# Reordering the task list around the aggregation phase, splitting the router-logit step in two, and moving the second layernorm's sqrt and scaling into the aggregation task

A Trainium2 kernel in raw Bass, reviewed for correctness before it was run.

## The reference

~~~python
import numpy as np
import jax
import jax.numpy as jnp
def _softmax(x, axis=-1):
    return jax.nn.softmax(x, axis=axis)
def _gelu(x):
    return jax.nn.gelu(x, approximate=True)
def _silu(x):
    return jax.nn.silu(x)
def _sigmoid(x):
    return jax.nn.sigmoid(x)
def _layernorm(x, axis=-1, eps=1e-05):
    m = jnp.mean(x, axis=axis, keepdims=True)
    v = jnp.var(x, axis=axis, keepdims=True)
    return (x - m) / jnp.sqrt(v + eps)
def _scatter_add(tgt, idx, src, axis=0):
    return tgt.at[idx].add(src)
def _segment_sum(src, seg, n):
    return jax.ops.segment_sum(src, seg, n)
kernel_name = 'mk_gps_d1_gnn_r32_078129'
def setup_inputs(seed: int=0):
    np.random.seed(seed)
    _w = jnp.asarray
    def _rec_inputs():
        import jax
        import jax.numpy as jnp
        _gk = jax.random.key(seed)
        x = -6.415e-05 + 1 * jax.random.normal(jax.random.fold_in(_gk, 1), (625, 512), jnp.float32)
        _s = jax.random.randint(jax.random.fold_in(_gk, 2), (5000,), 0, 625, jnp.int32)
        _d = jax.random.randint(jax.random.fold_in(_gk, 3), (5000,), 0, 625, jnp.int32)
        _loop = jnp.arange(625, dtype=jnp.int32)
        src = jnp.concatenate([_s, _d, _loop])
        dst = jnp.concatenate([_d, _s, _loop])
        _o = jnp.argsort(dst, stable=True)
        src = src[_o]
        dst = dst[_o]
        edge_type_3 = jax.random.randint(jax.random.fold_in(_gk, 12), (10625,), 0, 3, jnp.int32)
        node_type_3 = jax.random.randint(jax.random.fold_in(_gk, 13), (625,), 0, 3, jnp.int32)
        return (x, src, dst, edge_type_3, node_type_3)
    x, src, dst, edge_type_3, node_type_3 = _rec_inputs()
    def _L0_gnn_setup():
        import jax, jax.numpy as jnp
        import numpy as np
        N_NODES = 625
        N_EDGES = 150000
        D_IN = 512
        D_OUT = 512
        N_REL = 3
        N_NT = 3
        key = jax.random.key(seed)
        ks = jax.random.split(key, 8)
        x = jax.random.normal(ks[0], (N_NODES, D_IN), dtype=jnp.float32)
        W_rel = jax.random.normal(ks[1], (N_REL, D_IN, D_OUT), dtype=jnp.float32) * 0.02
        b_rel = jnp.zeros((N_REL, D_OUT), dtype=jnp.float32)
        W_self = jax.random.normal(ks[2], (N_NT, D_IN, D_OUT), dtype=jnp.float32) * 0.02
        b_self = jnp.zeros((N_NT, D_OUT), dtype=jnp.float32)
        edge_src = jax.random.randint(ks[3], (N_EDGES,), 0, N_NODES, dtype=jnp.int32)
        edge_dst = jax.random.randint(ks[4], (N_EDGES,), 0, N_NODES, dtype=jnp.int32)
        edge_type = jax.random.randint(ks[5], (N_EDGES,), 0, N_REL, dtype=jnp.int32)
        node_type = jax.random.randint(ks[6], (N_NODES,), 0, N_NT, dtype=jnp.int32)
        return {'x': x, 'W_rel': W_rel, 'b_rel': b_rel, 'W_self': W_self, 'b_self': b_self, 'edge_src': edge_src, 'edge_dst': edge_dst, 'edge_type': edge_type, 'node_type': node_type}
    _L0_gnn_all = _L0_gnn_setup()
    _L0_gnn_in = {k: v for k, v in _L0_gnn_all.items() if k in ('W_rel', 'b_rel', 'W_self', 'b_self')}
    del _L0_gnn_all
    def _L0_mix_setup():
        import jax, jax.numpy as jnp
        import numpy as np
        DIM = 512
        HEADS = 8
        def _reference_tuple_inner(x, Wqkv, temperature, Wproj, bproj):
            B, N, C = x.shape
            H = temperature.shape[0]
            D = C // H
            qkv = (x @ Wqkv.T).reshape(B, N, 3, H, D).transpose(2, 0, 3, 1, 4)
            q, k, v = (qkv[0], qkv[1], qkv[2])
            q = jax.nn.relu(q)
            k = jax.nn.relu(k)
            ksum = k.sum(axis=2)
            denom = jnp.clip(jnp.einsum('bhnd,bhd->bhn', q, ksum), 100.0)[..., None]
            attn = jnp.einsum('bhnd,bhne->bhde', k, v) * temperature
            attn1 = jnp.einsum('bhnd,bhde->bhne', q, attn)
            out = attn1 / denom
            y = out.transpose(0, 2, 1, 3).reshape(B, N, C) @ Wproj.T + bproj
            return (y, attn1)
        key = jax.random.key(seed)
        k1, k2, k3, k4 = jax.random.split(key, 4)
        head_dim = DIM // HEADS
        scale = head_dim ** (-0.5)
        x = jax.random.normal(k1, (4, 128, DIM), dtype=jnp.float32)
        Wqkv = jax.random.normal(k2, (3 * DIM, DIM), dtype=jnp.float32) * DIM ** (-0.5)
        temperature = jnp.ones((HEADS, 1, 1), dtype=jnp.float32) * scale
        Wproj = jax.random.normal(k3, (DIM, DIM), dtype=jnp.float32) * DIM ** (-0.5)
        bproj = jnp.zeros((DIM,), dtype=jnp.float32)
        return {'x': x, 'Wqkv': Wqkv, 'temperature': temperature, 'Wproj': Wproj, 'bproj': bproj}
    _L0_mix_all = _L0_mix_setup()
    _L0_mix_in = {k: v for k, v in _L0_mix_all.items() if k in ('Wqkv', 'temperature', 'Wproj', 'bproj')}
    del _L0_mix_all
    def _L0_ffn_setup():
        import jax, jax.numpy as jnp
        import numpy as np
        CAPACITY_FACTOR = 1.2
        key = jax.random.key(seed)
        k1, k2, k3 = jax.random.split(key, 3)
        B, S, D, E = (8, 128, 512, 16)
        x = jax.random.normal(k1, (B, S, D), dtype=jnp.float32)
        switch_w = jax.random.normal(k2, (E, D), dtype=jnp.float32) * 0.02
        switch_b = jnp.zeros((E,), dtype=jnp.float32)
        expert_w = jax.random.normal(k3, (E, D, D), dtype=jnp.float32) * 0.02
        expert_b = jnp.zeros((E, D), dtype=jnp.float32)
        return {'x': x, 'switch_w': switch_w, 'switch_b': switch_b, 'expert_w': expert_w, 'expert_b': expert_b}
    _L0_ffn_all = _L0_ffn_setup()
    _L0_ffn_in = {k: v for k, v in _L0_ffn_all.items() if k in ('switch_w', 'switch_b', 'expert_w', 'expert_b')}
    del _L0_ffn_all
    return {'x': x, 'src': src, 'dst': dst, 'edge_type_3': edge_type_3, 'node_type_3': node_type_3, 'L0_gnn_W_rel': _L0_gnn_in['W_rel'], 'L0_gnn_b_rel': _L0_gnn_in['b_rel'], 'L0_gnn_W_self': _L0_gnn_in['W_self'], 'L0_gnn_b_self': _L0_gnn_in['b_self'], 'L0_mix_Wqkv': _L0_mix_in['Wqkv'], 'L0_mix_temperature': _L0_mix_in['temperature'], 'L0_mix_Wproj': _L0_mix_in['Wproj'], 'L0_mix_bproj': _L0_mix_in['bproj'], 'L0_ffn_switch_w': _L0_ffn_in['switch_w'], 'L0_ffn_switch_b': _L0_ffn_in['switch_b'], 'L0_ffn_expert_w': _L0_ffn_in['expert_w'], 'L0_ffn_expert_b': _L0_ffn_in['expert_b']}
def reference(x, src, dst, edge_type_3, node_type_3, L0_gnn_W_rel, L0_gnn_b_rel, L0_gnn_W_self, L0_gnn_b_self, L0_mix_Wqkv, L0_mix_temperature, L0_mix_Wproj, L0_mix_bproj, L0_ffn_switch_w, L0_ffn_switch_b, L0_ffn_expert_w, L0_ffn_expert_b):
    import jax
    import jax.numpy as jnp
    def _L0_gnn_ref(x, W_rel, b_rel, W_self, b_self, edge_src, edge_dst, edge_type, node_type):
        import jax, jax.numpy as jnp
        import numpy as np
        N_NODES = 625
        N_EDGES = 150000
        D_IN = 512
        D_OUT = 512
        N_REL = 3
        N_NT = 3
        xr = jnp.einsum('nd,rde->rne', x, W_rel)
        msg = xr[edge_type, edge_src] + b_rel[edge_type]
        agg = jax.ops.segment_sum(msg, edge_dst, num_segments=N_NODES)
        xs = jnp.einsum('nd,tde->tne', x, W_self)
        h_self = xs[node_type, jnp.arange(N_NODES)] + b_self[node_type]
        return jax.nn.relu(h_self + agg)
    def _L0_mix_ref(x, Wqkv, temperature, Wproj, bproj):
        import jax, jax.numpy as jnp
        import numpy as np
        DIM = 512
        HEADS = 8
        def _reference_tuple_inner(x, Wqkv, temperature, Wproj, bproj):
            B, N, C = x.shape
            H = temperature.shape[0]
            D = C // H
            qkv = (x @ Wqkv.T).reshape(B, N, 3, H, D).transpose(2, 0, 3, 1, 4)
            q, k, v = (qkv[0], qkv[1], qkv[2])
            q = jax.nn.relu(q)
            k = jax.nn.relu(k)
            ksum = k.sum(axis=2)
            denom = jnp.clip(jnp.einsum('bhnd,bhd->bhn', q, ksum), 100.0)[..., None]
            attn = jnp.einsum('bhnd,bhne->bhde', k, v) * temperature
            attn1 = jnp.einsum('bhnd,bhde->bhne', q, attn)
            out = attn1 / denom
            y = out.transpose(0, 2, 1, 3).reshape(B, N, C) @ Wproj.T + bproj
            return (y, attn1)
        return _reference_tuple_inner(x, Wqkv, temperature, Wproj, bproj)[0]
    def _L0_ffn_ref(x, switch_w, switch_b, expert_w, expert_b):
        import jax, jax.numpy as jnp
        import numpy as np
        CAPACITY_FACTOR = 1.2
        B, S, D = x.shape
        E = switch_w.shape[0]
        N = B * S
        xf = x.reshape(N, D)
        logits = xf @ switch_w.T + switch_b
        probs = jax.nn.softmax(logits, axis=-1)
        route_probs = jnp.max(probs, axis=-1)
        routes = jnp.argmax(probs, axis=-1)
        oh = jax.nn.one_hot(routes, E, dtype=jnp.int32)
        pos = jnp.take_along_axis(jnp.cumsum(oh, axis=0), routes[:, None], axis=1)[:, 0] - 1
        capacity = int(CAPACITY_FACTOR * N / E)
        keep = pos < capacity
        buf = jnp.zeros((E, capacity, D), dtype=xf.dtype).at[routes, pos].set(xf)
        y = jnp.einsum('ecd,efd->ecf', buf, expert_w) + expert_b[:, None, :]
        gathered = y[routes, jnp.minimum(pos, capacity - 1)]
        out = jnp.where(keep[:, None], gathered, xf) * route_probs[:, None]
        return out.reshape(B, S, D)
    xn = _layernorm(x, axis=-1)
    x = x + _L0_gnn_ref(xn, L0_gnn_W_rel, L0_gnn_b_rel, L0_gnn_W_self, L0_gnn_b_self, src, dst, edge_type_3, node_type_3) + _L0_mix_ref(xn[None], L0_mix_Wqkv, L0_mix_temperature, L0_mix_Wproj, L0_mix_bproj)[0]
    x = x + _L0_ffn_ref(_layernorm(x, axis=-1)[None], L0_ffn_switch_w, L0_ffn_switch_b, L0_ffn_expert_w, L0_ffn_expert_b)[0]
    return x
_drawn_inputs = setup_inputs
def setup_inputs(seed=0):
    import zlib
    import numpy as np
    out = dict(_drawn_inputs(seed))
    spreads = {'L0_gnn_b_rel': (0.0, 0.1),
     'L0_gnn_b_self': (0.0, 0.1),
     'L0_mix_temperature': (0.125, 0.6),
     'L0_mix_bproj': (0.0, 0.1),
     'L0_ffn_switch_b': (0.0, 0.289),
     'L0_ffn_expert_b': (0.0, 0.752)}
    factors = {'L0_mix_Wqkv': 8.0, 'L0_mix_Wproj': 8.0}
    for name, (base, spread) in spreads.items():
        noise = np.random.default_rng([zlib.crc32(name.encode()), seed]).standard_normal(out[name].shape)
        drawn = base * np.exp(spread * noise) if base else spread * noise
        out[name] = jnp.asarray(drawn.astype(out[name].dtype))
    for name, factor in factors.items():
        out[name] = (out[name] * factor).astype(out[name].dtype)
    return out
~~~

## The kernel before

This version passed the check below.

Parts that the change does not touch are left out, as marked.

~~~python
import concourse.bass as bass
from concourse import mybir
from contextlib import ExitStack
def gps_layer_kernel(
    nc: bass.Bass,
    x: bass.AP,
    src: bass.AP,
    dst: bass.AP,
    edge_type: bass.AP,
    node_type: bass.AP,
    W_rel: bass.AP,
    b_rel: bass.AP,
    W_self: bass.AP,
    b_self: bass.AP,
    Wqkv: bass.AP,
    temperature: bass.AP,
    Wproj: bass.AP,
    bproj: bass.AP,
    switch_w: bass.AP,
    switch_b: bass.AP,
    expert_w: bass.AP,
    expert_b: bass.AP,
    out: bass.AP,
):
    F32, F16, I32, U32 = mybir.dt.float32, mybir.dt.float16, mybir.dt.int32, mybir.dt.uint32
    ALU = mybir.AluOpType
    ACT = mybir.ActivationFunctionType
    AX = mybir.AxisListType
    P = 128
    N, D = x.shape
    NE = src.shape[0]
    R = W_rel.shape[0]
    NTY = W_self.shape[0]
    H = temperature.shape[0]
    DH = D // H
    EX = switch_w.shape[0]
    CAP = int(1.2 * N / EX)
    NT = (N + P - 1) // P
    TAIL = N - (NT - 1) * P
    NP = NT * P
    KC = D // P
    HP = D // P
    EPS = 1e-5
    WS = 256.0
    RS = 1.0 / WS
    WIN = 32
    NW = NP // WIN
    WT = NW // NT
    J = 5
    GE = J * P
    NG = -(-NE // GE)
    NG += NG % 2
    EPAD = NG * GE
    EC = 85
    EP = NE // EC
    assert EP * EC == NE and EP <= P and NE + GE <= EPAD
    NOKEY = 5000.0
    CS = 48
    HALF = 64
    NBT = EX // 2
    OOB = 100000.0
    ctx = ExitStack()
    with ctx:
        def sb(name, shape, dt):
            return ctx.enter_context(nc.sbuf_tensor(name, shape, dt))
        def sem(name):
            return ctx.enter_context(nc.semaphore(name))
        NSTAGE, NSPLIT = 3, 4
# ... lines 69 to 119 left out
        swT = sb("swT", [P, KC, EX], F32)
        cnt = sb("cnt", [P, NW], F32)
        lim = sb("lim", [1, NW + 4], F32)
        num = sb("num", [1, NW], F32)
        limi = sb("limi", [1, NW + 1], I32)
        wkeys = sb("wkeys", [P, NW, 2, J], F32)
        gkeys = sb("gkeys", [P, 2, NG, J], F32)
        nt_i = sb("nt_i", [P, NT], I32)
        nmask = sb("nmask", [P, NTY, NT], F32)
        stats = sb("stats", [P, NT, 6], F32)
        mv = sb("mv", [P, NT, 2], F32)
        sd = sb("sd", [P, 4, NT], F32)
        den = sb("den", [P, 2, NT, H], F32)
        lg = sb("lg", [P, 4, NT, EX], F32)
        oh16 = sb("oh16", [P, NT, EX], F16)
        rt = sb("rt", [P, 12, NT], F32)
        slots = sb("slots", [P, 3, NT], I32)
        tbank = [ctx.enter_context(nc.psum_tensor(f"tbank{i}", [P, KC, P], F32)) for i in range(3)]
        mbank = [ctx.enter_context(nc.psum_tensor(f"mbank{i}", [P, D], F32)) for i in range(3)]
        abank = [ctx.enter_context(nc.psum_tensor(f"abank{i}", [P, D], F32)) for i in range(2)]
        key_dram = nc.dram_tensor("key_scratch", (2, EPAD), F32, kind="Internal").ap()
        buf_dram = nc.dram_tensor("buf_scratch", (EX * CS, D), F32, kind="Internal").ap()
        y_dram = nc.dram_tensor("y_scratch", (EX * CS, D), F32, kind="Internal").ap()
        EXPERTS = [f"e{e}" for e in range(EX)]
        MATS = ["k", "v", "q", "r0", "p", "r1", "r2", "s0", "s1", "s2"] + EXPERTS
        def turns(m):
            return [("turn", m, kc) for kc in range(KC)]
        def directs(m):
            return [("direct", m, h) for h in range(2)]
        def tiles(kind, *rest):
            return [(kind, *rest, t) for t in range(NT)]
        def weave(main, between):
            done, mixed = 0, []
            for i, task in enumerate(main):
                upto = -(-len(between) * (i + 1) // len(main))
                mixed += [task] + between[done:upto]
                done = upto
            return mixed
        def expert(e):
            return [("ex", e, kc) for kc in range(KC)]
        AHEAD = 8
        TASKS = turns("k") + tiles("x") + weave(tiles("mm", "k"), turns("v"))
        TASKS += weave(tiles("mm", "v"), turns("q") + [("bias",)])
        TASKS += [("kv",), ("ks",)]
        TASKS += weave(tiles("mm", "q"), directs("r0") + [("edge",)] + turns("p"))
        TASKS += weave(tiles("mm", "r0"), tiles("den") + directs("r1"))
        TASKS += weave(tiles("mm", "r1"), tiles("qt") + [("lim",)] + directs("r2"))
        TASKS += [("p", g) for g in range(HP)]
        TASKS += weave(tiles("y"), directs("s0"))
        TASKS += weave(tiles("mm", "r2"), directs("s1") + directs("s2") + [("sw",)])
        TASKS += [("ab",)]
        TASKS += [("agg", 0)] + turns("e0") + [("agg", 1)] + turns("e1") + [("lx", 0), ("agg", 2)] + turns("e2")
        TASKS += [("lx", 1), ("agg", 3)] + turns("e3") + [("lx", 2), ("agg", 4)] + turns("e4")[0:2] + [("lx", 3)]
        TASKS += turns("e4")[2:4] + [("lx", 4)] + turns("e5")[0:2] + [("cum",), ("route",)]
        TASKS += turns("e5")[2:4] + turns("e6") + turns("e7")
        TASKS += [("bt", 0)]
        for e in range(EX):
            if e % 2 == 0 and e // 2 + 1 < NBT:
                TASKS += [("bt", e // 2 + 1)]
            TASKS += weave(expert(e), turns(f"e{e + AHEAD}") if e + AHEAD < EX else [])
        class Ring:
            def __init__(self, banks, name):
                self.banks, self.readers, self.first = banks, [], {}
                self.filled, self.act, self.dve = sem(name + "_filled"), sem(name + "_act"), sem(name + "_dve")
            def add(self, task, readers):
                self.first[task] = len(self.readers)
                self.readers.append(readers)
            def bank(self, task):
                return self.banks[self.first[task] % len(self.banks)]
            def count(self, u, reader):
                return sum(reader in r for r in self.readers[:u + 1])
            def wait_filled(self, eng, task):
                eng.wait_ge(self.filled, self.first[task] + 1)
            def wait_act(self, eng, task):
                eng.wait_ge(self.act, self.count(self.first[task], "A"))
            def wait_free(self, eng, task):
# ... lines 196 to 200 left out
            def wait_use(self, eng, u):
                if "D" in self.readers[u]:
                    eng.wait_ge(self.dve, self.count(u, "D"))
                else:
                    eng.wait_ge(self.act, self.count(u, "A"))
        tr, mr = Ring(tbank, "turn"), Ring(mbank, "prod")
        MM_READERS = {"k": "A", "q": "A", "v": "D", "r": "AD", "s": "D"}
        for task in TASKS:
            kind = task[0]
            if kind == "turn":
                tr.add(task, "A" if task[1] == "p" else "AD")
            elif kind in ("x", "bt"):
                tr.add(task, "AD")
            elif kind in ("qt", "sw", "lx"):
                tr.add(task, "A")
            elif kind == "mm":
                mr.add(task, MM_READERS[task[1][0]])
            elif kind in ("kv", "y", "agg"):
                mr.add(task, "D")
            elif kind in ("ks", "p"):
                mr.add(task, "A")
            elif kind == "ab":
                for t in range(NT):
                    for r in range(NTY):
                        mr.add(("self", t, r), "D")
            elif kind == "ex" and task[2] == KC - 1:
                mr.add(("ex", task[1]), "AD")
        DIRECT = [task for task in TASKS if task[0] == "direct"]
# ... lines 229 to 238 left out
        PLACE = {"k": 0, "v": 1, "q": 2, "r0": 3, "r1": 0, "r2": 1, "s0": 2, "s1": 3, "s2": 4,
                 "e0": 5, "e1": 0, "e2": 1, "e3": 2, "e4": 3, "e5": 4, "e6": 6, "e7": 7}
        for e in range(AHEAD, EX):
            PLACE[f"e{e}"] = PLACE[f"e{e - AHEAD}"]
        FREED = {4: ("y", NT - 1), 5: ("y", NT - 1), 6: ("self", NT - 1, NTY - 1), 7: ("agg", NT - 1)}
        def last_use(m):
            if m[0] == "e":
                return ("ex", int(m[1:]))
            return ("self", NT - 1, int(m[1])) if m[0] == "s" else ("mm", m, NT - 1)
        BEFORE = {}
        for m in MATS:
# ... lines 250 to 292 left out
        N_CONST = 6
# ... lines 294 to 305 left out
        def wait_split(eng, m):
            if ("turn", m, KC - 1) in tr.first:
                tr.wait_emptied(eng, ("turn", m, KC - 1))
            else:
                eng.wait_ge(s_dlo, DIRECT.index(("direct", m, 1)) + 1)
# ... lines 311 to 317 left out
        def _(sp):
# ... lines 319 to 329 left out
            for i, m in enumerate(MATS):
                if i >= NSTAGE:
                    old = MATS[i - NSTAGE]
                    if ("turn", old, KC - 1) in tr.first:
                        tr.wait_filled(sp, ("turn", old, KC - 1))
                    else:
                        sp.wait_ge(s_dlo, DIRECT.index(("direct", old, 1)) + 1)
# ... lines 337 to 343 left out
        def _(pool):
# ... lines 345 to 410 left out
            for i in range(EX * CS // P):
                pool.dma_start(buf_dram[i * P:(i + 1) * P, :], zero).then_inc(s_zero, 16)
            mr.wait_emptied(pool, ("agg", NT - 1))
            nc.gpsimd.memset(buf_sb[:], 0.0).then_inc(s_const, 1)
            pool.wait_ge(s_zero, 16 * (EX * CS // P))
# ... lines 416 to 439 left out
        def _(pe):
            def turn(task, chunks):
                tr.wait_free(pe, task)
                for i, chunk in enumerate(chunks):
                    last = nc.tensor.transpose(tr.bank(task)[:, i, :], chunk, ident[:])
                last.then_inc(tr.filled, 1)
            def row_chunks(rows_of):
                return [rows_of[:, kc * P:(kc + 1) * P] for kc in range(KC)]
# ... lines 448 to 474 left out
            for task in TASKS:
# ... lines 476 to 483 left out
                elif kind == "mm":
                    m, bias = task[1], None
                    if m == "k":
                        tr.wait_emptied(pe, ("x", i))
                    if m == "r0" and i == 0:
                        pe.wait_ge(s_blo, 1)
# ... lines 490 to 496 left out
                elif kind == "kv":
                    mr.wait_free(pe, task)
                    mr.wait_emptied(pe, ("mm", "k", NT - 1))
                    mr.wait_emptied(pe, ("mm", "v", NT - 1))
                    for g in range(HP):
                        c = slice(g * P, (g + 1) * P)
# ... lines 503 to 506 left out
                elif kind == "ks":
# ... lines 508 to 512 left out
                    last.then_inc(mr.filled, 1)
                elif kind == "qt":
                    pe.wait_ge(s_qn, i + 1)
                    turn(task, row_chunks(q_sb[:, i, :]))
                    if i == 0:
                        pe.wait_ge(s_cnt, 1)
                        nc.tensor.matmul(abank[0][:, 0:NW], onesf[:], cnt[:], start=True, stop=True)\
                            .then_inc(s_cntp, 1)
                elif kind == "p":
                    if i == 0:
                        mr.wait_emptied(pe, ("kv",))
                        tr.wait_emptied(pe, ("turn", "p", KC - 1))
                    mr.wait_free(pe, task)
                    nc.tensor.matmul(mr.bank(task)[:], attnT[:, i, :], projT[:, i, :], start=True,
                                     stop=True).then_inc(mr.filled, 1)
                elif kind == "y":
                    if i == 0:
                        mr.wait_emptied(pe, ("p", HP - 1))
                        tr.wait_emptied(pe, ("qt", NT - 1))
                    mr.wait_free(pe, task)
                    for g in range(HP):
# ... lines 534 to 539 left out
                elif kind == "ab":
                    for r in range(NTY):
                        wait_split(pe, f"s{r}")
                    pe.wait_ge(s_lim, 1)
                    ordered = pe.value_load(limi[0:1, NW:NW + 1], min_val=0, max_val=1)
                    with pe.If(ordered > 0):
                        with pe.Fori(0, NT) as t:
                            for i in range(WT):
                                pe.wait_ge(s_abf, t * WT + i + 1)
                                pe.wait_ge(s_oh, t * WT + i + 1)
                                window(abank[i % 2], i % 2, True).then_inc(s_ohf, 1)
                                if i < NTY:
                                    self_product(t, i)
                    with pe.Else():
                        with pe.Fori(0, NW // 2) as pair:
                            for b in range(2):
                                pe.wait_ge(s_abf, pair * 2 + b + 1)
                                for o in range(2):
                                    pe.wait_ge(s_oh, (pair * 2 + b) * NG + o + 1)
                                    window(abank[b], o, o == 0).then_inc(s_ohf, 1)
                                with pe.Fori(1, NG // 2) as gp:
                                    for o in range(2):
                                        pe.wait_ge(s_oh, (pair * 2 + b) * NG + gp * 2 + o + 1)
                                        window(abank[b], o, False).then_inc(s_ohf, 1)
                        with pe.Fori(0, NT) as t:
                            for r in range(NTY):
                                self_product(t, r)
                elif kind == "sw":
                    tr.wait_free(pe, task)
                    for kc in range(KC):
                        last = nc.tensor.transpose(tr.bank(task)[:, 0, kc * EX:(kc + 1) * EX],
                                                   sw_sb[:, kc * P:(kc + 1) * P], ident[0:EX, 0:EX])
                    last.then_inc(tr.filled, 1)
                elif kind == "agg":
                    if i == 0:
                        mr.wait_emptied(pe, ("mm", f"r{R - 1}", NT - 1))
                        pe.wait_ge(s_abf, NW + 2)
                    mr.wait_free(pe, task)
                    for n in range(R * NT):
                        for part in range(2):
                            last = nc.tensor.matmul(mr.bank(task)[:], at_sb[:, n, i * P:(i + 1) * P],
                                                    xr[:, part, n, :], start=(n == 0 and part == 0),
                                                    stop=(n == R * NT - 1 and part == 1))
                    last.then_inc(mr.filled, 1)
                elif kind == "lx":
                    pe.wait_ge(s_ln, NT + i + 1)
                    turn(task, row_chunks(xs[:, i, :]))
                    tr.wait_emptied(pe, task)
                    for kc in range(KC):
                        last = nc.tensor.matmul(abank[0][:, i * EX:(i + 1) * EX], xfT[:, i % 2, kc, :],
                                                swT[:, kc, :], start=(kc == 0), stop=(kc == KC - 1))
                    last.then_inc(s_lgp, 1)
                elif kind == "cum":
                    pe.wait_ge(s_oh16, 1)
                    for t in range(NT):
                        for o in range(t + 1):
                            last = nc.tensor.matmul(abank[1][:, t * EX:(t + 1) * EX],
                                                    tri16[:] if o == t else ones16[:], oh16[:, o, :],
                                                    start=(o == 0), stop=(o == t))
                    last.then_inc(s_cum, 1)
                elif kind == "bt":
                    pe.wait_ge(s_buf, 32)
                    turn(task, row_chunks(buf_sb[:, i, :]))
                elif kind == "ex":
                    e, u = task[1], ("ex", task[1])
                    if i == 0:
                        tr.wait_emptied(pe, ("bt", e // 2))
                        wait_split(pe, f"e{e}")
                        mr.wait_free(pe, u)
                    for n, w in enumerate((hi_of(f"e{e}"), lo_of(f"e{e}"))):
                        last = nc.tensor.matmul(mr.bank(u)[:], bT[:, i, e, :], w[:, i, :],
                                                start=(i == 0 and n == 0), stop=(i == KC - 1 and n == 1))
                    if i == KC - 1:
                        last.then_inc(mr.filled, 1)
        @block.scalar
        def _(act):
            def flat(bank):
                return bank[:].rearrange("p k n -> p (k n)")
            act.wait_ge(s_mv, 1)
            nc.scalar.activation(sd[:, 1, :], sd[:, 0, :], ACT.Sqrt).then_inc(s_sd, 1)
            for task in TASKS:
                kind, i = task[0], task[-1]
                if kind in ("turn", "x", "qt", "sw", "lx", "bt"):
                    if kind == "turn" and i == 0 and task[1] != "p":
                        wait_place(act, task[1])
                    if kind == "bt" and i == 0:
                        mr.wait_emptied(act, ("agg", NT - 1))
                    if kind == "lx":
                        act.wait_ge(s_mv, i + 2)
                        nc.scalar.activation(sd[:, 1, i:i + 1], sd[:, 0, i:i + 1], ACT.Sqrt).then_inc(s_sd, 1)
                        if i >= 2:
                            act.wait_ge(s_lgp, i - 1)
                    tr.wait_filled(act, task)
                    bank = tr.bank(task)
                    if kind == "turn" and task[1] == "p":
                        ins = nc.scalar.activation(projT[:, i, :], flat(bank), ACT.Copy)
                    elif kind == "turn":
                        ins = nc.scalar.activation(hi_of(task[1])[:, i, :], flat(bank), ACT.Copy, scale=WS)
                    elif kind == "x":
                        ins = nc.scalar.activation(xhi[:, :, i * P:(i + 1) * P], bank[:], ACT.Copy)
                    elif kind == "qt":
                        ins = nc.scalar.activation(qnT[:, :, i * P:(i + 1) * P], bank[:], ACT.Copy)
                    elif kind == "sw":
                        ins = nc.scalar.activation(swT[:].rearrange("p k e -> p (k e)"), bank[:, 0, 0:KC * EX],
                                                   ACT.Copy)
                    elif kind == "lx":
                        ins = nc.scalar.activation(xfT[:, i % 2, :, :], bank[:], ACT.Copy)
                    else:
                        ins = nc.scalar.activation(bT[:, :, 2 * i:2 * i + 2, 0:HALF],
                                                   bank[:].rearrange("p k (e c) -> p k e c", e=2),
                                                   ACT.Copy, scale=WS)
                    ins.then_inc(tr.act, 1)
                elif kind == "direct":
                    m = task[1]
# ... lines 654 to 659 left out
                elif kind == "bias":
                    act.wait_ge(s_par, 9 * 16)
                    nc.scalar.activation(brow_hi[:], brow[:], ACT.Copy, scale=WS).then_inc(s_bhi, 1)
                elif kind == "mm" and task[1][0] in "kqr":
                    m = task[1]
                    mr.wait_filled(act, task)
# ... lines 666 to 668 left out
                    else:
                        nc.scalar.activation((k_sb if m == "k" else q_sb)[:, i, :], mr.bank(task)[:], ACT.Relu,
                                             scale=RS * RS).then_inc(mr.act, 1)
                elif kind == "ks":
                    mr.wait_filled(act, task)
                    nc.scalar.activation(ksumB, mr.bank(task)[:], ACT.Copy).then_inc(mr.act, 1)
                elif kind == "p":
                    mr.wait_filled(act, task)
                    nc.scalar.activation(Pm[:, i, :], mr.bank(task)[:], ACT.Copy).then_inc(mr.act, 1)
                elif kind == "ab":
                    act.sem_inc(s_abf, 2)
                    act.wait_ge(s_zero, 16 * (EX * CS // P))
                    act.wait_ge(s_kst, 64)
                    counts = at_sb[:].rearrange("p (r s) n -> p s r n", s=NT)
                    def empty_window(w, b):
                        v = abank[b][:, 0:NT * R * WIN].rearrange("p (s r d) -> p s r d", s=NT, r=R)
                        nc.scalar.activation(counts[:, :, :, bass.ds(w * WIN, WIN)], v, ACT.Copy)\
                            .then_inc(s_abf, 1)
                    act.wait_ge(s_lim, 1)
                    ordered = act.value_load(limi[0:1, NW:NW + 1], min_val=0, max_val=1)
                    with act.If(ordered > 0):
                        with act.Fori(0, NW // 2) as pair:
                            for b in range(2):
                                act.wait_ge(s_ohf, pair * 2 + b + 1 + 2)
                                empty_window(pair * 2 + b, b)
                    with act.Else():
                        with act.Fori(0, NW // 2) as pair:
                            for b in range(2):
                                act.wait_ge(s_ohf, (pair * 2 + b + 1) * NG + 2)
                                empty_window(pair * 2 + b, b)
                elif kind == "route":
                    act.wait_ge(s_exd, 1)
                    nc.scalar.activation(lg[:, 3, :, :], lg[:, 2, :, :], ACT.Exp).then_inc(s_exp, 1)
                elif kind == "ex" and i == KC - 1:
                    e, u = task[1], ("ex", task[1])
                    if e >= 2:
                        mr.wait_emptied(act, ("ex", e - 2))
                    mr.wait_filled(act, u)
                    nc.scalar.activation(ylow[0:CS, e % 2, :], mr.bank(u)[HALF:HALF + CS, :], ACT.Copy,
                                         scale=RS * RS).then_inc(mr.act, 1)
                    if e >= 1:
                        store_expert(act, e - 1)
            store_expert(act, EX - 1)
        @block.vector
        def _(dve):
            steps = [0]
            def link(ins):
                steps[0] += 1
                ins.then_inc(s_step, 1)
                dve.wait_ge(s_step, steps[0])
            V = nc.vector
            def deviation(c, n):
                link(V.reciprocal(sd[:, 2, c:c + n], sd[:, 1, c:c + n]))
                link(V.tensor_tensor(sd[:, 2, c:c + n], sd[:, 2, c:c + n], sd[:, 0, c:c + n], ALU.mult))
                link(V.tensor_tensor(sd[:, 2, c:c + n], sd[:, 2, c:c + n], sd[:, 1, c:c + n], ALU.add))
                link(V.reciprocal(sd[:, 3, c:c + n], sd[:, 2, c:c + n]))
            def turned_low(task, low, high, scale):
                tr.wait_act(dve, task)
                V.scalar_tensor_tensor(out=low, in0=tr.bank(task)[:], scalar=scale, in1=high, op0=ALU.mult,
                                       op1=ALU.subtract).then_inc(tr.dve, 1)
            def kcn(ap):
                return ap.rearrange("p (k n) -> p k n", k=KC)
# ... lines 731 to 735 left out
            dve.wait_ge(s_step, steps[0])
            V.tensor_scalar(sd[:, 0, :], mv[:, :, 1], EPS, None, ALU.add).then_inc(s_mv, 1)
            dve.wait_ge(s_sd, 1)
            deviation(0, NT)
            link(V.tensor_scalar(sd[:, 3, :], sd[:, 3, :], 2.0 * WS, None, ALU.mult))
            for t in range(NT):
                V.tensor_scalar(xs[:, t, :], x_sb[:, t, :], mv[:, t, 0:1], sd[:, 3, t:t + 1], ALU.subtract,
                                ALU.mult).then_inc(s_ln, 1)
            def edge_keys():
# ... lines 745 to 750 left out
                V.scalar_tensor_tensor(out=ef[0:EP, 3, :], in0=cmp[0:EP, 0, :], scalar=float(NP),
                                       in1=ef[0:EP, 1, :], op0=ALU.mult, op1=ALU.add).then_inc(s_ekey, 1)
                for w in range(NW - 1):
                    link(V.tensor_scalar(cmp[0:EP, 1, :], ef[0:EP, 1, :], float(WIN * (w + 1)), 0.0, ALU.is_lt,
                                         ALU.add, accum_out=cnt[0:EP, w:w + 1]))
                dve.wait_ge(s_ekey, 1)
                link(V.tensor_tensor(cmp[0:EP, 0, :], ef[0:EP, 1, :], ef[0:EP, 2, :], ALU.is_gt))
                V.tensor_reduce(cnt[0:EP, NW - 1:NW], cmp[0:EP, 0, :], AX.X, ALU.add).then_inc(s_cnt, 1)
            def edge_limits():
                link(V.memset(lim[:], 0.0))
                dve.wait_ge(s_cntp, 1)
                link(V.tensor_copy(lim[:, 1:NW], abank[0][0:1, 0:NW - 1]))
                link(V.memset(lim[:, NW:NW + 1], float(NE)))
                link(V.tensor_tensor(num[:], lim[:, 1:NW + 1], lim[:, 0:NW], ALU.subtract))
                link(V.tensor_reduce(lim[:, NW + 1:NW + 2], num[:], AX.X, ALU.max))
                link(V.tensor_scalar(lim[:, NW + 2:NW + 3], lim[:, NW + 1:NW + 2], float(GE), None, ALU.is_le))
                link(V.tensor_scalar(lim[:, NW + 3:NW + 4], abank[0][0:1, NW - 1:NW], 0.0, None, ALU.is_equal))
                link(V.tensor_tensor(lim[:, NW:NW + 1], lim[:, NW + 2:NW + 3], lim[:, NW + 3:NW + 4], ALU.mult))
                V.tensor_copy(limi[:], lim[:, 0:NW + 1]).then_inc(s_lim, 1)
            def onehots(b, w, keys_s, keys_d):
                V.tensor_tensor(onehot_d[:, b], iota_d[:, :, bass.ds(w * WIN, WIN)].unsqueeze(1)
# ... lines 772 to 788 left out
            for task in TASKS:
# ... lines 790 to 812 left out
                elif kind == "edge":
                    edge_keys()
                elif kind == "lim":
                    edge_limits()
                elif kind == "mm" and task[1] == "v":
                    mr.wait_filled(dve, task)
                    V.tensor_scalar(v_sb[:, i, :], mr.bank(task)[:], RS * RS, None, ALU.mult).then_inc(mr.dve, 1)
                elif kind == "mm" and task[1][0] == "r":
                    n = int(task[1][1]) * NT + i
                    mr.wait_act(dve, task)
# ... lines 823 to 825 left out
                elif kind == "kv":
# ... lines 827 to 833 left out
                    last.then_inc(mr.dve, 1)
                elif kind == "den":
                    if i == 0:
                        mr.wait_act(dve, ("ks",))
                        mr.wait_act(dve, ("mm", "q", NT - 1))
                    link(V.tensor_tensor(prod[:, i % 2, :], q_sb[:, i, :], ksumB, ALU.mult))
                    link(V.tensor_reduce(den[:, 0, i, :], prod[:, i % 2, :].rearrange("p (h d) -> p h d", h=H),
                                         AX.X, ALU.add))
                    link(V.tensor_scalar(den[:, 0, i, :], den[:, 0, i, :], 100.0, None, ALU.max))
                    link(V.reciprocal(den[:, 1, i, :], den[:, 0, i, :]))
                    qv = q_sb[:, i, :].rearrange("p (h d) -> p h d", h=H)
                    V.tensor_tensor(qv, qv, den[:, 1, i, :].unsqueeze(2).to_broadcast([P, H, DH]), ALU.mult)\
                        .then_inc(s_qn, 1)
                elif kind == "y":
                    mr.wait_filled(dve, task)
                    V.tensor_tensor(x_sb[:, i, :], mr.bank(task)[:], x_sb[:, i, :], ALU.add).then_inc(mr.dve, 1)
                elif kind == "ab":
                    link(V.memset(onehot_s[:, :, :, N:N + 1], 1.0))
                    V.memset(onehot_s[:, :, :, N + 1:NP], 0.0).then_inc(s_ohf, 2)
                    dve.wait_ge(s_const, 4)
                    dve.wait_ge(s_wk, 16 * NW)
                    dve.wait_ge(s_gk, 32)
                    ordered = dve.value_load(limi[0:1, NW:NW + 1], min_val=0, max_val=1)
                    with dve.If(ordered > 0):
                        with dve.Fori(0, NT) as t:
                            for i in range(WT):
                                dve.wait_ge(s_ohf, t * WT + i + 1)
                                kw = wkeys[:, bass.ds(t * WT + i, 1), :, :]
                                onehots(i % 2, t * WT + i, kw[:, :, 0, :],
                                        kw[:, :, 1, :].rearrange("p w j -> p j w"))
                                if i >= 1:
                                    self_term(t, i - 1)
                    with dve.Else():
                        with dve.Fori(0, NW) as w:
                            with dve.Fori(0, NG // 2) as gp:
                                for o in range(2):
                                    dve.wait_ge(s_ohf, w * NG + gp * 2 + o + 1)
                                    kg = gkeys[:, :, bass.ds(gp * 2 + o, 1), :]
                                    onehots(o, w, kg[:, 0], kg[:, 1].rearrange("p w j -> p j w"))
                        with dve.Fori(0, NT) as t:
                            for r in range(NTY):
                                self_term(t, r)
                elif kind == "agg":
                    if i == 0:
                        mr.wait_emptied(dve, ("self", NT - 1, NTY - 1))
                    mr.wait_filled(dve, task)
                    V.scalar_tensor_tensor(out=xs[:, i, :], in0=mr.bank(task)[:], scalar=RS, in1=xs[:, i, :],
                                           op0=ALU.mult, op1=ALU.add).then_inc(mr.dve, 1)
                    mr.wait_emptied(dve, task)
                    link(V.scalar_tensor_tensor(out=x_sb[:, i, :], in0=xs[:, i, :], scalar=0.0,
                                                in1=x_sb[:, i, :], op0=ALU.max, op1=ALU.add))
                    link(V.bn_stats(stats[:, i, :], x_sb[:, i, :]))
                    link(V.bn_aggr(mv[:, i, :], stats[:, i, :]))
                    V.tensor_scalar(sd[:, 0, i:i + 1], mv[:, i, 1:2], EPS, None, ALU.add).then_inc(s_mv, 1)
                elif kind == "lx":
                    dve.wait_ge(s_sd, i + 2)
                    deviation(i, 1)
                    link(V.tensor_scalar(sd[:, 3, i:i + 1], sd[:, 3, i:i + 1], 2.0, None, ALU.mult))
                    V.tensor_scalar(xs[:, i, :], x_sb[:, i, :], mv[:, i, 0:1], sd[:, 3, i:i + 1],
                                    ALU.subtract, ALU.mult).then_inc(s_ln, 1)
                elif kind == "cum":
                    dve.wait_ge(s_lgp, NT)
                    link(V.tensor_tensor(lg[:, 0, :, :],
                                         abank[0][:, 0:NT * EX].rearrange("p (t e) -> p t e", t=NT),
                                         swb[:].unsqueeze(1).to_broadcast([P, NT, EX]), ALU.add))
                    link(V.tensor_reduce(rt[:, 1, :], lg[:, 0, :, :], AX.X, ALU.max))
                    top = rt[:, 1, :].unsqueeze(2).to_broadcast([P, NT, EX])
                    link(V.tensor_tensor(lg[:, 1, :, :], lg[:, 0, :, :], top, ALU.is_equal))
                    ie = iota_e[:].unsqueeze(1).to_broadcast([P, NT, EX])
                    link(V.tensor_tensor(lg[:, 1, :, :], lg[:, 1, :, :], ie, ALU.mult))
                    link(V.tensor_reduce(rt[:, 2, :], lg[:, 1, :, :], AX.X, ALU.min))
                    V.tensor_tensor(oh16[:], ie, rt[:, 2, :].unsqueeze(2).to_broadcast([P, NT, EX]),
                                    ALU.is_equal).then_inc(s_oh16, 1)
                    V.tensor_tensor(lg[:, 2, :, :], lg[:, 0, :, :], top, ALU.subtract).then_inc(s_exd, 1)
                elif kind == "route":
                    dve.wait_ge(s_cum, 1)
                    dve.wait_ge(s_oh16, 1)
# ... lines 911 to 931 left out
                elif kind == "bt":
                    tr.wait_act(dve, task)
                    for h in range(2):
                        last = V.scalar_tensor_tensor(
                            out=bT[:, :, 2 * i + h, HALF:P], in0=tr.bank(task)[:, :, h * HALF:(h + 1) * HALF],
                            scalar=WS, in1=bT[:, :, 2 * i + h, 0:HALF], op0=ALU.mult, op1=ALU.subtract)
                    last.then_inc(tr.dve, 1)
                elif kind == "ex" and i == KC - 1:
                    e, u = task[1], ("ex", task[1])
                    if e >= 2:
# ... lines 942 to 956 left out
_INS = ['x', 'src', 'dst', 'edge_type_3', 'node_type_3', 'L0_gnn_W_rel', 'L0_gnn_b_rel', 'L0_gnn_W_self',
        'L0_gnn_b_self', 'L0_mix_Wqkv', 'L0_mix_temperature', 'L0_mix_Wproj', 'L0_mix_bproj', 'L0_ffn_switch_w',
        'L0_ffn_switch_b', 'L0_ffn_expert_w', 'L0_ffn_expert_b']
def kernel(**inputs):
    import numpy as _np
    import concourse.bacc as _bacc
    from concourse import mybir as _mybir
    from concourse.bass_utils import run_bass_kernel_spmd as _run
    nc = _bacc.Bacc("TRN2", target_bir_lowering=False, num_devices=1)
    arrays, args = {}, []
    for name in _INS:
        a = _np.ascontiguousarray(inputs[name])
        arrays[f"in_{name}_dram"] = a
        args.append(nc.dram_tensor(f"in_{name}_dram", a.shape, _mybir.dt.from_np(a.dtype), kind="ExternalInput").ap())
    shape = inputs['x'].shape
    args.append(nc.dram_tensor("out_0_dram", shape, _mybir.dt.float32, kind="ExternalOutput").ap())
# ... lines 973 to 976 left out
~~~

## The change

The rewrite aims to keep the tensor engine busy around the adjacency build and the aggregation. Direct weight splits move ahead of the attention work, and experts 0 to 2 are transposed before the adjacency phase. The logit step becomes a transpose task "lx" and a later matmul task "lo", so the tensor engine need not wait at once for the copy out of PSUM. The second layernorm now finishes inside "agg", and ScalarE empties adjacency windows in the same tile-by-window loop as the other engines.

~~~diff
--- before.py
+++ after.py
@@ -161,18 +161,19 @@
         TASKS = turns("k") + tiles("x") + weave(tiles("mm", "k"), turns("v"))
         TASKS += weave(tiles("mm", "v"), turns("q") + [("bias",)])
         TASKS += [("kv",), ("ks",)]
         TASKS += weave(tiles("mm", "q"), directs("r0") + [("edge",)] + turns("p"))
-        TASKS += weave(tiles("mm", "r0"), tiles("den") + directs("r1"))
-        TASKS += weave(tiles("mm", "r1"), tiles("qt") + [("lim",)] + directs("r2"))
+        TASKS += weave(tiles("mm", "r0"), directs("r1") + tiles("den"))
+        TASKS += weave(tiles("mm", "r1"), directs("r2") + tiles("qt") + [("lim",)])
         TASKS += [("p", g) for g in range(HP)]
         TASKS += weave(tiles("y"), directs("s0"))
-        TASKS += weave(tiles("mm", "r2"), directs("s1") + directs("s2") + [("sw",)])
+        TASKS += weave(tiles("mm", "r2"), directs("s1") + directs("s2") + turns("e0") + [("sw",)] + turns("e1"))
+        TASKS += turns("e2")
         TASKS += [("ab",)]
-        TASKS += [("agg", 0)] + turns("e0") + [("agg", 1)] + turns("e1") + [("lx", 0), ("agg", 2)] + turns("e2")
-        TASKS += [("lx", 1), ("agg", 3)] + turns("e3") + [("lx", 2), ("agg", 4)] + turns("e4")[0:2] + [("lx", 3)]
-        TASKS += turns("e4")[2:4] + [("lx", 4)] + turns("e5")[0:2] + [("cum",), ("route",)]
-        TASKS += turns("e5")[2:4] + turns("e6") + turns("e7")
+        TASKS += [("agg", 0)] + turns("e3") + [("agg", 1), ("lx", 0)] + turns("e4") + [("agg", 2), ("lo", 0), ("lx", 1)]
+        TASKS += turns("e5")[0:3] + [("agg", 3), ("lo", 1), ("lx", 2)] + turns("e5")[3:4] + turns("e6")[0:2]
+        TASKS += [("agg", 4), ("lo", 2), ("lx", 3)] + turns("e6")[2:4] + [("lo", 3)] + turns("e7")[0:2] + [("lx", 4)]
+        TASKS += [("lo", 4), ("cum",)] + turns("e7")[2:4] + [("route",)]
         TASKS += [("bt", 0)]
         for e in range(EX):
             if e % 2 == 0 and e // 2 + 1 < NBT:
                 TASKS += [("bt", e // 2 + 1)]
@@ -583,9 +584,10 @@
                     last.then_inc(mr.filled, 1)
                 elif kind == "lx":
                     pe.wait_ge(s_ln, NT + i + 1)
                     turn(task, row_chunks(xs[:, i, :]))
-                    tr.wait_emptied(pe, task)
+                elif kind == "lo":
+                    tr.wait_emptied(pe, ("lx", i))
                     for kc in range(KC):
                         last = nc.tensor.matmul(abank[0][:, i * EX:(i + 1) * EX], xfT[:, i % 2, kc, :],
                                                 swT[:, kc, :], start=(kc == 0), stop=(kc == KC - 1))
                     last.then_inc(s_lgp, 1)
@@ -623,13 +625,10 @@
                     if kind == "turn" and i == 0 and task[1] != "p":
                         wait_place(act, task[1])
                     if kind == "bt" and i == 0:
                         mr.wait_emptied(act, ("agg", NT - 1))
-                    if kind == "lx":
-                        act.wait_ge(s_mv, i + 2)
-                        nc.scalar.activation(sd[:, 1, i:i + 1], sd[:, 0, i:i + 1], ACT.Sqrt).then_inc(s_sd, 1)
-                        if i >= 2:
-                            act.wait_ge(s_lgp, i - 1)
+                    if kind == "lx" and i >= 2:
+                        act.wait_ge(s_lgp, i - 1)
                     tr.wait_filled(act, task)
                     bank = tr.bank(task)
                     if kind == "turn" and task[1] == "p":
                         ins = nc.scalar.activation(projT[:, i, :], flat(bank), ACT.Copy)
@@ -686,17 +685,20 @@
                             .then_inc(s_abf, 1)
                     act.wait_ge(s_lim, 1)
                     ordered = act.value_load(limi[0:1, NW:NW + 1], min_val=0, max_val=1)
                     with act.If(ordered > 0):
-                        with act.Fori(0, NW // 2) as pair:
-                            for b in range(2):
-                                act.wait_ge(s_ohf, pair * 2 + b + 1 + 2)
-                                empty_window(pair * 2 + b, b)
+                        with act.Fori(0, NT) as t:
+                            for i in range(WT):
+                                act.wait_ge(s_ohf, t * WT + i + 1 + 2)
+                                empty_window(t * WT + i, i % 2)
                     with act.Else():
                         with act.Fori(0, NW // 2) as pair:
                             for b in range(2):
                                 act.wait_ge(s_ohf, (pair * 2 + b + 1) * NG + 2)
                                 empty_window(pair * 2 + b, b)
+                elif kind == "agg":
+                    act.wait_ge(s_mv, i + 2)
+                    nc.scalar.activation(sd[:, 1, i:i + 1], sd[:, 0, i:i + 1], ACT.Sqrt).then_inc(s_sd, 1)
                 elif kind == "route":
                     act.wait_ge(s_exd, 1)
                     nc.scalar.activation(lg[:, 3, :, :], lg[:, 2, :, :], ACT.Exp).then_inc(s_exp, 1)
                 elif kind == "ex" and i == KC - 1:
@@ -884,9 +886,8 @@
                                                 in1=x_sb[:, i, :], op0=ALU.max, op1=ALU.add))
                     link(V.bn_stats(stats[:, i, :], x_sb[:, i, :]))
                     link(V.bn_aggr(mv[:, i, :], stats[:, i, :]))
                     V.tensor_scalar(sd[:, 0, i:i + 1], mv[:, i, 1:2], EPS, None, ALU.add).then_inc(s_mv, 1)
-                elif kind == "lx":
                     dve.wait_ge(s_sd, i + 2)
                     deviation(i, 1)
                     link(V.tensor_scalar(sd[:, 3, i:i + 1], sd[:, 3, i:i + 1], 2.0, None, ALU.mult))
                     V.tensor_scalar(xs[:, i, :], x_sb[:, i, :], mv[:, i, 0:1], sd[:, 3, i:i + 1],
~~~

## The check

The check is the build for the chip, then a run in the instruction-level simulator with its race detector on. The run must end, and the outputs must be finite and agree with the reference within bounds. The ways it can end:

A. it passes
B. a data race: two accesses to the same memory (SBUF, PSUM or DRAM) that nothing orders, a PSUM bank conflict among them
C. a semaphore race: a wait that different increments can meet, or an increment or clear that is not ordered with a wait and can change what the wait sees
D. deadlock or hang: instructions wait on each other for ever, whether the build finds the cycle, the simulator stops, or the run times out
E. NaN or inf turns up in an output or on the way
F. wrong values: finite, but they differ from the reference by more than the check allows
G. a read of memory that was never written or still holds another tile's data, or an access out of bounds
H. the build refuses the kernel: no space, an operand or instruction that the hardware rules do not allow, or a check of the builder such as low-precision accumulation
I. the chip stops the program with an error

## The review, before the run

**Deadlock.** PE, ScalarE and VectorE walk one `TASKS` list, so a cycle among them needs a wait on a later task or inside one task.
- DVE `agg i` now waits `s_sd >= i + 2`. ScalarE supplies it in its own `agg i`, after `s_mv >= i + 2`, which DVE raises earlier in that task. With the initial increment of each semaphore, the counts are exact for i = 0..4.
- PE `lx i` waits `s_ln >= NT + i + 1`, raised by DVE in `agg i`. Every `lx i` is listed after `agg i`.
- ScalarE `lx i` for i >= 2 waits `s_lgp >= i - 1`, so lx 2, 3 and 4 need lo 0, 1 and 2. Each is listed earlier.
- `cum` needs `s_lgp >= 5`. `lo 4` directly precedes it.

**xfT reuse.** The buffer is `xfT[:, i % 2]`. The `s_lgp` wait means `lo (i-2)` has finished reading before lx i overwrites it. `lo` itself waits `tr.wait_emptied(pe, ("lx", i))`, so the copy has landed.

**PSUM.**
- `tr` positions are computed from the new `TASKS`, so bank choice and free waits follow the reorder. `lo` owns no ring entry and needs none.
- The `mr` sequence is unchanged: k, v, kv, ks, q, r0, r1, p, y, r2, self, agg, ex. The looped self products keep their banks.
- In `abank[0]`, each `lo` group runs its four matmuls back to back, so no start flag interrupts an open group. The last window is drained by `pe.wait_ge(s_abf, NW + 2)` before `agg 0`. DVE reads only after all five groups.

**Window loop on ScalarE.** `t * WT + i` covers 0..19 with WT = 4, and bank `i % 2` equals w % 2. The wait `t * WT + i + 1 + 2` equals the old value for each window. The last slice ends at 19*32+32 = 640 = NP.

**Weight places.**
- e1 (place 0) follows mm r1, and e2 (place 1) is listed after the last mm r2.
- e3, e4 and e5 follow the self products of s0, s1 and s2.
- e6 needs the last self product, and e7's first turn is listed after `agg 4`.
- e0 uses place 5, which `FREED` releases at `("y", NT - 1)`. Its turns are now listed before `ab`.

**Staging.** e0, e1 and e2 load once the s0, s1 and s2 directs are consumed. e3 waits for e0's last turn. None of this depends on `ab`. The earlier r1 and r2 directs need only q's turns and r0's directs to free their stages.

**DVE ordering.** The s_mv → Sqrt → s_sd chain orders DVE's write of `sd[:, 0]` before `deviation`. The old `xs[:, i]` is consumed by a linked instruction before being overwritten. The normalised `xs` write has no `link`, but its later readers are ordered through s_ln, lx, lo and s_lgp. The VectorE page of the Trainium skill warns that same-engine program order alone is not enough. The new code does not rely on it.

**Numerics and shapes.** Arithmetic, tiles and dtypes are unchanged, so error bounds and space are as before.

**Least trusted place.** e0 and e2 are now written before `ab`, and e6 partly before `agg 4`. If places 5, 0, 1 or 6 share memory with the one-hot tiles or another `ab` buffer in the parts left out, the old order would have hidden a race.
- Place 5 cannot overlap `at_sb` or `xr`, since e0 was already written while `agg` 1 to 4 read them.
- `FREED` distinguishes y from self and agg, which suggests deliberate accounting.
- e6 is written after ScalarE has waited for the last window, so an overlap with the one-hots would be ordered there.

A: 82%, B: 9%, C: 2%, D: 3%, E: 0.5%, F: 1.5%, G: 1%, H: 0.8%, I: 0.2%

Forecast: A.

## The result

The version passed the check.

## Which parts matter

Each of these was run through the same check:

- the change without its part at lines 587 to 587 (from `tr.wait_emptied(pe, task)`) of the kernel before: passed the check
- the change without its part at lines 627 to 631 (from `if kind == "lx":`) of the kernel before: failed with a data race ("RaceCondition: Single-core race (core 0) / WRITE(sd) without proper synchronization with prior op READ(sd) which is DVE instruction #328, but this WRITE is only synchronized with DVE instructions through #327. / Prior Instruction I-3672 : DVE Reciprocal wait:S[deviation_ready]>=4 out=[dt.float32@sd_set+12:[[20, 128], [1, 1]]] in=[dt.float32@sd_set+7:[[20, 128], [1, 1]]]  update:S[dve_step]++1")
- the change without its part at lines 690 to 693 (from `with act.Fori(0, NW // 2) as pair:`) of the kernel before: passed the check

## Why

The version passed, so the explanation is what orders each moved access. One of the three part-removed runs failed, and it shows which condition carries the change.

**The s_mv / s_sd handshake.** Both semaphores are raised once before the task loop. In `agg i`, DVE raises s_mv on `V.tensor_scalar(sd[:, 0, i:i + 1], ...)`. ScalarE's new branch waits `act.wait_ge(s_mv, i + 2)`, writes `sd[:, 1, i:i + 1]` and raises s_sd. DVE then runs `dve.wait_ge(s_sd, i + 2)` before `deviation(i, 1)`. This needs exactly one s_sd increment per tile.

The failing run kept the old block in `lx` beside the new one in `agg`, so each tile raised s_sd twice. ScalarE's order is agg 0, turns e3, agg 1, lx 0, turns e4, agg 2. The count goes 1 (start), 2, 3, and then 4 at lx 0. DVE's wait in `agg 2` is for 4, so lx 0's increment satisfies it before ScalarE has taken the square root for tile 2.

The message matches. The Reciprocal waits `S[deviation_ready]>=4`, reads offset 7 and writes offset 12. In a [4, 5] tile those are row 1, column 2 and row 2, column 2. The write that conflicts fits ScalarE's Sqrt in `agg 2`, which is ordered only by the s_mv increment in front of the Reciprocal. That reading of the write is deduced, since the message does not print the writing instruction.

**Why the square root had to move.** Suppose it had stayed only in `lx` while DVE waited in `agg` (not run). DVE would stand at `agg 0`, and `lx 0` comes after the four turns of e3. The fourth turn reuses the first one's bank in the three-bank ring, and that turn has readers "AD". PE would wait for DVE to empty it, ScalarE for PE to fill it, and DVE for ScalarE's Sqrt: a deadlock.

**xfT.** `lo` waits `tr.wait_emptied(pe, ("lx", i))`, so the copy has landed before the matmuls read it. The run without this part passed: there the old line stands in place of the `lo` branch, so PE waits and runs the matmuls inside `lx` as before. The split is therefore not needed for correctness. Before `lx i` overwrites `xfT[:, i % 2]`, ScalarE waits `s_lgp >= i - 1`, which `lo (i - 2)` has raised. Without the wait in `lo`, PE could read xfT too early, as in `lo 4`, which directly follows `lx 4` (not run).

**Logits in abank[0].** `pe.wait_ge(s_abf, NW + 2)` at `agg 0` shows the last window drained before `lo 0` writes. Each `lo` closes its four-matmul group before the next starts. DVE reads the logits only after `s_lgp >= NT`.

**Window loop.** With NT = 5, WT = 4 and NW = 20, `t * WT + i` takes the same 20 values as `pair * 2 + b`, with the same bank parity and the same wait. The run with the old loop passed.

**Not settled.** The pass supports the earlier expert turns, but the body of `wait_place` and the memory shared by places 5 to 7 are not printed. No timing is given.

## On a chip

The Trainium skill's PSUM page says the chip raises no error when one accumulation group clears another's bits, so the five logit groups in `abank[0]` rest on the code's closing each group before the next opens. The pass covers one run's data, and a branch of `ordered` that it did not take would be unchecked on a chip as well. No chip run is shown.

## The review in hindsight

The forecast was right. The deciding step was the count: "With the initial increment of each semaphore, the counts are exact for i = 0..4." The failing part-removed run turns on exactly this, because a second increment per tile let DVE pass its wait one square root early.

The window-loop paragraph, that each wait equals the old value, agrees with the run that kept the old loop. The argument about xfT put its weight on the wait inside `lo`, and the run without that part, which keeps the same wait in front of the matmuls inside `lx`, is consistent with that.

The least-trusted place, memory shared by the earlier expert weights, was fairly left open because the layout lines are not printed. The pass shows no race there.

One thin spot is the deadlock section. It checks that each supplier is listed no later than its waiter, but does not follow the three-bank turn ring through `agg`. That ring is why the square root had to move along with DVE's half of the work.

## What to carry to other kernels

When a semaphore increment moves from one task to another, check that the old place no longer raises it. A wait on a running count accepts an extra increment as if it were the next one, and in the part-removed run that became a data race two tiles later. Recount the semaphore in the producer's program order, starting from its value before the loop, and name the exact increment that meets each wait.
